# Edge step of the GNN kernel: the sender rows enter the hidden-layer PSUM bank by tensor-engine transposes ahead of the accumulating matmuls

A Trainium2 kernel in raw Bass, reviewed for correctness before it was run.

## The reference

~~~python
import numpy as np
import jax
import jax.numpy as jnp
def _softmax(x, axis=-1):
    return jax.nn.softmax(x, axis=axis)
def _gelu(x):
    return jax.nn.gelu(x, approximate=True)
def _silu(x):
    return jax.nn.silu(x)
def _sigmoid(x):
    return jax.nn.sigmoid(x)
def _layernorm(x, axis=-1, eps=1e-05):
    m = jnp.mean(x, axis=axis, keepdims=True)
    v = jnp.var(x, axis=axis, keepdims=True)
    return (x - m) / jnp.sqrt(v + eps)
def _scatter_add(tgt, idx, src, axis=0):
    return tgt.at[idx].add(src)
def _segment_sum(src, seg, n):
    return jax.ops.segment_sum(src, seg, n)
kernel_name = 'mk_gnn_preln_d2_gnn_r8_d6076e'
def setup_inputs(seed: int=0):
    np.random.seed(seed)
    _w = jnp.asarray
    def _rec_inputs():
        import jax
        import jax.numpy as jnp
        _gk = jax.random.key(seed)
        x = -0.0009044 + 1 * jax.random.normal(jax.random.fold_in(_gk, 1), (12500, 16), jnp.float32)
        src = jax.random.randint(jax.random.fold_in(_gk, 2), (400000,), 0, 12500, jnp.int32)
        dst = jax.random.randint(jax.random.fold_in(_gk, 3), (400000,), 0, 12500, jnp.int32)
        _o = jnp.argsort(dst, stable=True)
        src = src[_o]
        dst = dst[_o]
        edge_attr_8 = -0.00019784 + 0.999804 * jax.random.normal(jax.random.fold_in(_gk, 12), (400000, 8), jnp.float32)
        return (x, src, dst, edge_attr_8)
    x, src, dst, edge_attr_8 = _rec_inputs()
    def _L0_gnn_setup():
        import jax, jax.numpy as jnp
        import numpy as np
        N_NODES = 12500
        key = jax.random.key(seed)
        k1, k2, k3 = jax.random.split(key, 3)
        features = jax.random.normal(k1, (N_NODES, 16), dtype=jnp.float32)
        src = jax.random.randint(k2, (625000,), 0, N_NODES, dtype=jnp.int64)
        dst = jax.random.randint(k3, (625000,), 0, N_NODES, dtype=jnp.int64)
        return {'features': features, 'src': src, 'dst': dst}
    _L0_gnn_all = _L0_gnn_setup()
    _L0_gnn_in = {k: v for k, v in _L0_gnn_all.items() if k in ()}
    del _L0_gnn_all
    def _L1_gnn_setup():
        import jax, jax.numpy as jnp
        import numpy as np
        N = 6250
        E = 100000
        S = 2
        D_NODE_IN, D_EDGE_IN, D, H, D_OUT = (16, 8, 64, 64, 16)
        LN_EPS = 1e-05
        def _mlp(x, w0, b0, w1, b1):
            return jax.nn.silu(x @ w0 + b0) @ w1 + b1
        def _ln(x, g, b):
            m = jnp.mean(x, axis=-1, keepdims=True)
            v = jnp.var(x, axis=-1, keepdims=True)
            return (x - m) * jax.lax.rsqrt(v + LN_EPS) * g + b
        key = jax.random.key(seed)
        ks = iter(jax.random.split(key, 40))
        p = lambda shape: jax.random.normal(next(ks), shape, dtype=jnp.float32) * 0.1
        inp = {'node_feat': jax.random.normal(next(ks), (N, D_NODE_IN), dtype=jnp.float32), 'edge_feat': jax.random.normal(next(ks), (E, D_EDGE_IN), dtype=jnp.float32), 'senders': jax.random.randint(next(ks), (E,), 0, N, dtype=jnp.int32), 'receivers': jax.random.randint(next(ks), (E,), 0, N, dtype=jnp.int32), 'node_enc_w0': p((D_NODE_IN, H)), 'node_enc_b0': p((H,)), 'node_enc_w1': p((H, D)), 'node_enc_b1': p((D,)), 'node_enc_g': jnp.ones((D,), jnp.float32), 'node_enc_beta': jnp.zeros((D,), jnp.float32), 'edge_enc_w0': p((D_EDGE_IN, H)), 'edge_enc_b0': p((H,)), 'edge_enc_w1': p((H, D)), 'edge_enc_b1': p((D,)), 'edge_enc_g': jnp.ones((D,), jnp.float32), 'edge_enc_beta': jnp.zeros((D,), jnp.float32), 'edge_blk_w0': p((S, 3 * D, H)), 'edge_blk_b0': p((S, H)), 'edge_blk_w1': p((S, H, D)), 'edge_blk_b1': p((S, D)), 'edge_blk_g': jnp.ones((S, D), jnp.float32), 'edge_blk_beta': jnp.zeros((S, D), jnp.float32), 'node_blk_w0': p((S, 2 * D, H)), 'node_blk_b0': p((S, H)), 'node_blk_w1': p((S, H, D)), 'node_blk_b1': p((S, D)), 'node_blk_g': jnp.ones((S, D), jnp.float32), 'node_blk_beta': jnp.zeros((S, D), jnp.float32), 'dec_w0': p((D, H)), 'dec_b0': p((H,)), 'dec_w1': p((H, D_OUT)), 'dec_b1': p((D_OUT,))}
        return inp
    _L1_gnn_all = _L1_gnn_setup()
    _L1_gnn_in = {k: v for k, v in _L1_gnn_all.items() if k in ('node_enc_w0', 'node_enc_b0', 'node_enc_w1', 'node_enc_b1', 'node_enc_g', 'node_enc_beta', 'edge_enc_w0', 'edge_enc_b0', 'edge_enc_w1', 'edge_enc_b1', 'edge_enc_g', 'edge_enc_beta', 'edge_blk_w0', 'edge_blk_b0', 'edge_blk_w1', 'edge_blk_b1', 'edge_blk_g', 'edge_blk_beta', 'node_blk_w0', 'node_blk_b0', 'node_blk_w1', 'node_blk_b1', 'node_blk_g', 'node_blk_beta', 'dec_w0', 'dec_b0', 'dec_w1', 'dec_b1')}
    del _L1_gnn_all
    return {'x': x, 'src': src, 'dst': dst, 'edge_attr_8': edge_attr_8, 'L1_gnn_node_enc_w0': _L1_gnn_in['node_enc_w0'], 'L1_gnn_node_enc_b0': _L1_gnn_in['node_enc_b0'], 'L1_gnn_node_enc_w1': _L1_gnn_in['node_enc_w1'], 'L1_gnn_node_enc_b1': _L1_gnn_in['node_enc_b1'], 'L1_gnn_node_enc_g': _L1_gnn_in['node_enc_g'], 'L1_gnn_node_enc_beta': _L1_gnn_in['node_enc_beta'], 'L1_gnn_edge_enc_w0': _L1_gnn_in['edge_enc_w0'], 'L1_gnn_edge_enc_b0': _L1_gnn_in['edge_enc_b0'], 'L1_gnn_edge_enc_w1': _L1_gnn_in['edge_enc_w1'], 'L1_gnn_edge_enc_b1': _L1_gnn_in['edge_enc_b1'], 'L1_gnn_edge_enc_g': _L1_gnn_in['edge_enc_g'], 'L1_gnn_edge_enc_beta': _L1_gnn_in['edge_enc_beta'], 'L1_gnn_edge_blk_w0': _L1_gnn_in['edge_blk_w0'], 'L1_gnn_edge_blk_b0': _L1_gnn_in['edge_blk_b0'], 'L1_gnn_edge_blk_w1': _L1_gnn_in['edge_blk_w1'], 'L1_gnn_edge_blk_b1': _L1_gnn_in['edge_blk_b1'], 'L1_gnn_edge_blk_g': _L1_gnn_in['edge_blk_g'], 'L1_gnn_edge_blk_beta': _L1_gnn_in['edge_blk_beta'], 'L1_gnn_node_blk_w0': _L1_gnn_in['node_blk_w0'], 'L1_gnn_node_blk_b0': _L1_gnn_in['node_blk_b0'], 'L1_gnn_node_blk_w1': _L1_gnn_in['node_blk_w1'], 'L1_gnn_node_blk_b1': _L1_gnn_in['node_blk_b1'], 'L1_gnn_node_blk_g': _L1_gnn_in['node_blk_g'], 'L1_gnn_node_blk_beta': _L1_gnn_in['node_blk_beta'], 'L1_gnn_dec_w0': _L1_gnn_in['dec_w0'], 'L1_gnn_dec_b0': _L1_gnn_in['dec_b0'], 'L1_gnn_dec_w1': _L1_gnn_in['dec_w1'], 'L1_gnn_dec_b1': _L1_gnn_in['dec_b1']}
def reference(x, src, dst, edge_attr_8, L1_gnn_node_enc_w0, L1_gnn_node_enc_b0, L1_gnn_node_enc_w1, L1_gnn_node_enc_b1, L1_gnn_node_enc_g, L1_gnn_node_enc_beta, L1_gnn_edge_enc_w0, L1_gnn_edge_enc_b0, L1_gnn_edge_enc_w1, L1_gnn_edge_enc_b1, L1_gnn_edge_enc_g, L1_gnn_edge_enc_beta, L1_gnn_edge_blk_w0, L1_gnn_edge_blk_b0, L1_gnn_edge_blk_w1, L1_gnn_edge_blk_b1, L1_gnn_edge_blk_g, L1_gnn_edge_blk_beta, L1_gnn_node_blk_w0, L1_gnn_node_blk_b0, L1_gnn_node_blk_w1, L1_gnn_node_blk_b1, L1_gnn_node_blk_g, L1_gnn_node_blk_beta, L1_gnn_dec_w0, L1_gnn_dec_b0, L1_gnn_dec_w1, L1_gnn_dec_b1):
    import jax
    import jax.numpy as jnp
    def _L0_gnn_ref(features, src, dst):
        import jax, jax.numpy as jnp
        import numpy as np
        N_NODES = 12500
        n = features.shape[0]
        ones = jnp.ones(src.shape[0], dtype=features.dtype)
        out_deg = jnp.zeros(n, dtype=features.dtype).at[src].add(ones)
        out_deg = jnp.clip(out_deg, 1.0, None)
        in_deg = jnp.zeros(n, dtype=features.dtype).at[dst].add(ones)
        in_deg = jnp.clip(in_deg, 1.0, None)
        x = features * (out_deg ** (-0.5))[:, None]
        agg = jnp.zeros_like(features).at[dst].add(x[src])
        return agg * (in_deg ** (-0.5))[:, None]
    def _L1_gnn_ref(node_feat, edge_feat, senders, receivers, node_enc_w0, node_enc_b0, node_enc_w1, node_enc_b1, node_enc_g, node_enc_beta, edge_enc_w0, edge_enc_b0, edge_enc_w1, edge_enc_b1, edge_enc_g, edge_enc_beta, edge_blk_w0, edge_blk_b0, edge_blk_w1, edge_blk_b1, edge_blk_g, edge_blk_beta, node_blk_w0, node_blk_b0, node_blk_w1, node_blk_b1, node_blk_g, node_blk_beta, dec_w0, dec_b0, dec_w1, dec_b1):
        import jax, jax.numpy as jnp
        import numpy as np
        N = 6250
        E = 100000
        S = 2
        D_NODE_IN, D_EDGE_IN, D, H, D_OUT = (16, 8, 64, 64, 16)
        LN_EPS = 1e-05
        def _mlp(x, w0, b0, w1, b1):
            return jax.nn.silu(x @ w0 + b0) @ w1 + b1
        def _ln(x, g, b):
            m = jnp.mean(x, axis=-1, keepdims=True)
            v = jnp.var(x, axis=-1, keepdims=True)
            return (x - m) * jax.lax.rsqrt(v + LN_EPS) * g + b
        num_nodes = node_feat.shape[0]
        n = _ln(_mlp(node_feat, node_enc_w0, node_enc_b0, node_enc_w1, node_enc_b1), node_enc_g, node_enc_beta)
        e = _ln(_mlp(edge_feat, edge_enc_w0, edge_enc_b0, edge_enc_w1, edge_enc_b1), edge_enc_g, edge_enc_beta)
        for s in range(S):
            ce = jnp.concatenate([e, n[senders], n[receivers]], axis=-1)
            e = e + _ln(_mlp(ce, edge_blk_w0[s], edge_blk_b0[s], edge_blk_w1[s], edge_blk_b1[s]), edge_blk_g[s], edge_blk_beta[s])
            agg = jax.ops.segment_sum(e.astype(jnp.float32), receivers, num_segments=num_nodes)
            cn = jnp.concatenate([n, agg.astype(n.dtype)], axis=-1)
            n = n + _ln(_mlp(cn, node_blk_w0[s], node_blk_b0[s], node_blk_w1[s], node_blk_b1[s]), node_blk_g[s], node_blk_beta[s])
        return _mlp(n, dec_w0, dec_b0, dec_w1, dec_b1)
    h = jnp.maximum(_layernorm(x, axis=-1), 0.0)
    x = x + _L0_gnn_ref(h, src, dst)
    h = jnp.maximum(_layernorm(x, axis=-1), 0.0)
    x = x + _L1_gnn_ref(h, edge_attr_8, src, dst, L1_gnn_node_enc_w0, L1_gnn_node_enc_b0, L1_gnn_node_enc_w1, L1_gnn_node_enc_b1, L1_gnn_node_enc_g, L1_gnn_node_enc_beta, L1_gnn_edge_enc_w0, L1_gnn_edge_enc_b0, L1_gnn_edge_enc_w1, L1_gnn_edge_enc_b1, L1_gnn_edge_enc_g, L1_gnn_edge_enc_beta, L1_gnn_edge_blk_w0, L1_gnn_edge_blk_b0, L1_gnn_edge_blk_w1, L1_gnn_edge_blk_b1, L1_gnn_edge_blk_g, L1_gnn_edge_blk_beta, L1_gnn_node_blk_w0, L1_gnn_node_blk_b0, L1_gnn_node_blk_w1, L1_gnn_node_blk_b1, L1_gnn_node_blk_g, L1_gnn_node_blk_beta, L1_gnn_dec_w0, L1_gnn_dec_b0, L1_gnn_dec_w1, L1_gnn_dec_b1)
    return x
_drawn_inputs = setup_inputs
def setup_inputs(seed=0):
    import zlib
    import numpy as np
    out = dict(_drawn_inputs(seed))
    spreads = {'L1_gnn_node_enc_g': (1.0, 0.2),
     'L1_gnn_node_enc_beta': (0.0, 0.1),
     'L1_gnn_edge_enc_g': (1.0, 0.2),
     'L1_gnn_edge_enc_beta': (0.0, 0.1),
     'L1_gnn_edge_blk_g': (1.0, 0.2),
     'L1_gnn_edge_blk_beta': (0.0, 0.1),
     'L1_gnn_node_blk_g': (1.0, 0.2),
     'L1_gnn_node_blk_beta': (0.0, 0.1)}
    factors = {'L1_gnn_node_blk_b0': 47.755, 'L1_gnn_node_blk_b1': 32.799, 'L1_gnn_dec_b0': 2.767}
    for name, (base, spread) in spreads.items():
        noise = np.random.default_rng([zlib.crc32(name.encode()), seed]).standard_normal(out[name].shape)
        drawn = base * np.exp(spread * noise) if base else spread * noise
        out[name] = jnp.asarray(drawn.astype(out[name].dtype))
    for name, factor in factors.items():
        out[name] = (out[name] * factor).astype(out[name].dtype)
    return out
~~~

## The kernel before

This version passed the check below.

Parts that the change does not touch are left out, as marked.

~~~python
from contextlib import ExitStack, contextmanager
import concourse.bass as bass
from concourse import mybir
ALU = mybir.AluOpType
ACT = mybir.ActivationFunctionType
AX_X = mybir.AxisListType.X
F32 = mybir.dt.float32
BF16 = mybir.dt.bfloat16
I32 = mybir.dt.int32
U32 = mybir.dt.uint32
P = 128
N_NODES, N_EDGES, X_DIM, E_DIM, D, OUT_DIM, STEPS = 12500, 400000, 16, 8, 64, 16, 2
TILES = 4
CHUNK = TILES * P
ROUND = 2 * CHUNK
WIN = 64
HALF = 6656
NODES = 2 * HALF
HI = NODES // P
NT = HALF // 512
PAD_NODE = N_NODES
PAD_DST = 20000
XROW = 64
XG = 32
DEG_ROW = XROW + X_DIM
LAST_BASE = WIN * (-(-N_NODES // WIN))
BLOCK_E = P * P
QUAD = 4
FAST_ROUNDS = QUAD * -(-N_EDGES // (QUAD * ROUND))
FAST_BLOCKS = -(-FAST_ROUNDS * ROUND // BLOCK_E)
WINDOWS = -(-N_NODES // WIN)
SLOT_CHUNKS = -(-N_EDGES // CHUNK) + WINDOWS
MAX_BLOCKS = -(-SLOT_CHUNKS * CHUNK // BLOCK_E)
SLOTS = MAX_BLOCKS * BLOCK_E
MAX_ROUNDS = SLOTS // ROUND
EPS = 1e-5
VEC = ["edge_enc", "edge_blk0", "edge_blk1", "node_enc", "node_blk0", "node_blk1"]
EDGE_MLPS = ["edge_enc", "edge_blk0", "edge_blk1"]
# ... lines 39 to 41 left out
NVEC = DEC_B0 + 1
@contextmanager
def semaphores(nc, tag):
    made = []
    def sem(name):
        made.append(nc.alloc_semaphore(name=tag + name))
# ... lines 48 to 51 left out
class Slot:
# ... lines 53 to 62 left out
    @property
    def half(self):
        return self.b % 2
def wait(eng, sem, slot, per=1):
    if slot.exists():
        eng.wait_ge(sem, slot.n * per + per)
def landed(eng, sems, slot, per=16):
    if slot.exists():
        eng.wait_ge(sems[slot.b], slot.m * per + per)
# ... lines 72 to 85 left out
def gnn_kernel(nc, x, src, dst, edge_attr, w, out):
    with ExitStack() as ctx:
        def sb(name, shape, dt=F32):
            return ctx.enter_context(nc.sbuf_tensor(name, shape, dt))
        def dram(name, shape, dt=F32):
            return nc.dram_tensor(name, shape, dt, kind="Internal").ap()
# ... lines 92 to 136 left out
        with ExitStack() as c1:
# ... lines 138 to 145 left out
            chunk_i = c1.enter_context(nc.sbuf_tensor("chunk_i", [P, n_full + 1, CHUNK], I32))
            chunk_f = c1.enter_context(nc.sbuf_tensor("chunk_f", [P, n_full + 1, CHUNK], F32))
            rest_i = c1.enter_context(nc.sbuf_tensor("rest_i", [1, n_rest], I32))
            rest_f = c1.enter_context(nc.sbuf_tensor("rest_f", [1, n_rest], F32))
            low = c1.enter_context(nc.sbuf_tensor("low", [P, n_full + 2], F32))
            high = c1.enter_context(nc.sbuf_tensor("high", [P, n_full + 2], F32))
            far = c1.enter_context(nc.sbuf_tensor("far", [P, 1], F32))
            first_f = c1.enter_context(nc.sbuf_tensor("first_f", [P, n_full + 2], F32))
            count_f = c1.enter_context(nc.sbuf_tensor("count_f", [1, 3], F32))
            sqx = c1.enter_context(nc.sbuf_tensor("sqx", [P, HI, X_DIM], F32))
            red = c1.enter_context(nc.sbuf_tensor("red_x", [P, HI], F32))
            rinv = c1.enter_context(nc.sbuf_tensor("rinv_x", [P, HI], F32))
            full = N_NODES // P
            far_ps = c1.enter_context(nc.psum_tensor("far_ps", [P, 512], F32))
            iota_i = c1.enter_context(nc.sbuf_tensor("iota_i", [P, P], I32))
            iota_p = c1.enter_context(nc.sbuf_tensor("iota_p", [P, 1], I32))
            tmp = c1.enter_context(nc.sbuf_tensor("tmp", [P, P], F32))
            hi_p = c1.enter_context(nc.sbuf_tensor("hi_p", [P, 1], F32))
            pad_s = c1.enter_context(nc.sbuf_tensor("pad_s", [P, 1024], I32))
            pad_t = c1.enter_context(nc.sbuf_tensor("pad_t", [P, 1024], I32))
            pad_a = c1.enter_context(nc.sbuf_tensor("pad_a", [P, 8 * 1024], F32))
            vm_ps = c1.enter_context(nc.psum_tensor("vm_ps", [P, 512], F32))
            row_ps = c1.enter_context(nc.psum_tensor("row_ps", [P, 512], F32))
            aw_ps = c1.enter_context(nc.psum_tensor("aw_ps", [P, 512], F32))
            fix_ps = c1.enter_context(nc.psum_tensor("fix_ps", [P, 512], F32))
            aw_raw = [c1.enter_context(nc.sbuf_tensor(f"aw_raw{s}", [D, D], F32)) for s in range(STEPS)]
            part_bf = c1.enter_context(nc.sbuf_tensor("part_bf", [P, 3 * D], BF16))
            rest_b = c1.enter_context(nc.sbuf_tensor("rest_b", [P, 3 * D], F32))
            ones_d = c1.enter_context(nc.sbuf_tensor("ones_d", [D, P], F32))
            diag = [c1.enter_context(nc.sbuf_tensor(f"diag{k}", [D, D], F32)) for k in range(3)]
            carry = [c1.enter_context(nc.sbuf_tensor(f"carry{s}", [D, XROW + XG], F32)) for s in range(STEPS)]
            zero_list = [enc_w0, nenc_w0, dec_w0, *w1.values(), *ew0, *nw0]
            with nc.Block() as block:
                @block.sync
                def _(sp):
# ... lines 181 to 188 left out
                    sp.dma_start(x1[0:N_NODES - full * P, full, :], x[full * P:, :]).then_inc(s_x, 16)
                    def load(t, ap, slow=False):
                        sp.dma_start(t, ap, allow_slow_non_contiguous=slow).then_inc(s_ld, 16)
                        n_ld[0] += 1
# ... lines 193 to 347 left out
                def _(pe):
                    pe.wait_ge(s_far, 1)
                    nc.tensor.matmul(far_ps[0:1, 0:P], far[:, 0:1], ident[:, :], start=True, stop=True).then_inc(s_far_row, 1)
                    pe.wait_ge(s_ld, 16 * n_ld[0])
                    nc.tensor.matmul(vm_ps[:, 0:NVEC], mean_w[:, :], vecs[:, :], start=True, stop=True).then_inc(s_vm, 1)
# ... lines 353 to 358 left out
                    nc.tensor.matmul(fix_ps[:, 0:1], ew0[1][:, :], vecs[:, c:c + 1], start=True, stop=True).then_inc(s_rows, 1)
        sort_by_window(nc, src, dst, edge_attr, src_d, dst_d, attr_d, base_d, count_sb, row_f, part_f, ident)
        edge_lists(nc, src_d, dst_d, base_d, local_d, lists_d, base_sb, deg, row_bf, ident, count_sb)
        scaled_senders(nc, hx, deg, xg_d)
        first_layer(nc, lists_d, attr_d, xg_d, edge_d, base_sb, agg, enc_w0, w1["edge_enc"], b1_parts[:, 0, :, :].rearrange("p j d -> p (j d)"), one_bf, sum_g, ident,
                    row_f, vecs, eps_c, count_sb)
        vv = dict(nc=nc, agg=agg, node=node, x1=x1, vecs=vecs, mean_w=mean_w, ident=ident, eps_c=eps_c,
                  ps_d=ps_d, pr_d=pr_d)
        node_phase(**vv, mlp="node_enc", w_in=nenc_w0, w_mid=w1["node_enc"], proj=proj_w[0], first=True)
        for s in range(STEPS):
            edge_step(nc, lists_d, local_d, edge_d, ps_d, pr_d, base_sb, agg, ew0[s], w1[f"edge_blk{s}"], b1_parts[:, s + 1, :, :].rearrange("p j d -> p (j d)"), one_bf,
                      ident, row_f, part64, vecs, eps_c, f"edge_blk{s}", s < STEPS - 1, count_sb)
            node_phase(**vv, mlp=f"node_blk{s}", w_in=nw0[s], w_mid=w1[f"node_blk{s}"], w_agg=agg_w[s],
                       proj=proj_w[s + 1] if s < STEPS - 1 else None,
                       dec=(dec_w0, dec_w1, dec_b1, out) if s == STEPS - 1 else None)
def sort_by_window(nc, src, dst, edge_attr, src_d, dst_d, attr_d, base_d, count_sb, row_f, part_f, ident):
    with ExitStack() as ctx:
        def sb(name, shape, dt=F32):
            return ctx.enter_context(nc.sbuf_tensor("so_" + name, shape, dt))
        def ps(name):
            return ctx.enter_context(nc.psum_tensor("so_ps_" + name, [P, 512], F32))
        sem = ctx.enter_context(semaphores(nc, "so_"))
        W = 2 * P
        N_TILES = N_EDGES // P
        FILL = 8
# ... lines 384 to 407 left out
        with nc.Block() as block:
            @block.sync
            def _(sp):
                sort = sp.value_load(count_sb[0:1, 0:1], min_val=0, max_val=1)
                with sp.If(sort > 0):
# ... lines 413 to 430 left out
                    with sp.Fori(1, N_TILES) as t:
                        body(t, False)
                    sp.wait_ge(fills, 3 * FILL * 16)
                    sp.wait_ge(base_out, 16)
# ... lines 435 to 460 left out
            def _(pe):
                sort = pe.value_load(count_sb[0:1, 0:1], min_val=0, max_val=1)
                with pe.If(sort > 0):
                    pe.wait_ge(dstep, 4)
                    def count(t, first):
                        pe.wait_ge(onehot_ok, t + 1)
                        for q in range(2):
                            ins = nc.tensor.matmul(size_ps[:, q:q + 1], onehot[:, P * q:P * q + P], ones[:, 0:1],
                                                   start=first and q == 0, stop=False, skip_group_check=True)
                        ins.then_inc(binned, 1)
                    count(0, True)
                    with pe.Fori(1, N_TILES) as t:
                        count(t, False)
                    pe.wait_ge(sized, 1)
                    nc.tensor.matmul(start_ps[:, 0:1], before[:, :], size_f[:, 0:1], start=True, stop=True)
                    nc.tensor.matmul(start_ps[:, 1:2], before[:, :], size_f[:, 1:2], start=True, stop=False)
                    nc.tensor.matmul(start_ps[:, 1:2], ones[:, :], size_f[:, 0:1], start=False, stop=True).then_inc(started, 1)
                    pe.wait_ge(curs_ok, 1)
                    for q in range(2):
                        nc.tensor.matmul(rank_ps[0:1, P * q:P * q + P], start[:, q:q + 1], ident[:, :], start=True, stop=True)
                    for half in range(2):
                        c = slice(MAX_ROUNDS * half, MAX_ROUNDS * half + MAX_ROUNDS)
                        for q in range(2):
                            ins = nc.tensor.matmul(base_ps[half][0:1, 0:MAX_ROUNDS], ones[:, 0:1], begun[q][:, c],
                                                   start=q == 0, stop=q == 1)
                    ins.then_inc(started, 1)
                    def rank(t):
                        pe.wait_ge(onehot_ok, t + (N_TILES + 1))
                        nc.tensor.matmul(rank_ps[:, 0:W], before[:, :], onehot[:, :], start=True, stop=False)
                        nc.tensor.matmul(rank_ps[:, 0:W], ones[0:1, :], cursor[:, :], start=False, stop=True)
                        nc.tensor.matmul(more_ps[0:1, 0:W], ones[:, 0:1], onehot[:, :], start=True, stop=True).then_inc(ranked, 1)
                    rank(0)
# ... lines 493 to 495 left out
            def _(dve):
                v = nc.vector
                sort = dve.value_load(count_sb[0:1, 0:1], min_val=0, max_val=1)
                with dve.If(sort > 0):
# ... lines 500 to 528 left out
                    step(v.tensor_scalar(cursor[:, :], rank_ps[0:1, 0:W], float(CHUNK), None, ALU.mult))
                    for half in range(2):
                        step(v.tensor_scalar(base_f[:, MAX_ROUNDS * half:MAX_ROUNDS * half + MAX_ROUNDS],
                                             base_ps[half][0:1, 0:MAX_ROUNDS], float(WIN), float(-WIN), ALU.mult, ALU.add))
                    v.tensor_scalar(base[:, :], base_f[:, :], float(LAST_BASE), None, ALU.min).then_inc(based, 1)
                    def place(t, first):
# ... lines 535 to 551 left out
                    with dve.Fori(1, N_TILES) as t:
                        place(t, False)
def edge_lists(nc, src_d, dst_d, base_d, local_d, lists_d, base_sb, deg, row_bf, ident, count_sb):
    with ExitStack() as ctx:
        def sb(name, shape, dt=F32):
            return ctx.enter_context(nc.sbuf_tensor("el_" + name, shape, dt))
# ... lines 558 to 570 left out
        GT = 16
        NHI = -(-(N_NODES + 1) // P)
# ... lines 573 to 576 left out
        t_ps = ctx.enter_context(nc.psum_tensor("el_tps", [P, 512], F32))
        d_ps = ctx.enter_context(nc.psum_tensor("el_dps", [P, 512], F32))
# ... lines 579 to 582 left out
        G = P // GT
        with nc.Block() as block:
# ... lines 585 to 667 left out
            def _(pe):
                pe.wait_ge(zero_ok, 3)
                nc.tensor.matmul(d_ps[:, 0:NHI], zeros[:, :], zeros[:, 0:NHI], start=True, stop=False, skip_group_check=True)
                def body(k):
                    pe.wait_ge(rows_f, k + 1)
                    if not (isinstance(k, int) and k == 0):
                        pe.wait_ge(idx_ok, k * 3)
                        pe.wait_ge(lists_ok, k)
                    nc.tensor.transpose(t_ps[:, 0:P], srow_f[:, :], ident[:, :])
                    nc.tensor.transpose(t_ps[:, P:2 * P], local_f[:, :], ident[:, :]).then_inc(tr_done, 1)
                    for g in range(G):
                        pe.wait_ge(onehots, k * G + (g + 1))
                        for j in range(GT):
                            ins = nc.tensor.matmul(d_ps[:, 0:NHI], one_lo[g % 2][:, :, j], one_hi[g % 2][:, :, j],
                                                   start=False, stop=False, skip_group_check=True)
                        ins.then_inc(hist, 1)
                blocks = load_count(pe, count_sb, "blocks")
                body(0)
                with pe.Fori(1, blocks) as k:
                    body(k)
                nc.tensor.matmul(d_ps[:, 0:NHI], zeros[:, :], zeros[:, 0:NHI], start=False, stop=True,
                                 skip_group_check=True).then_inc(deg_ok, 1)
def norm_rows(nc, dve_step, act_step, h, t_in, sq, red, rinv, eps_c, n, var_ok=None):
    v = nc.vector
# ... lines 692 to 705 left out
def scaled_senders(nc, hx, deg, xg_d):
    with ExitStack() as ctx:
        def sb(name, shape, dt=F32):
            return ctx.enter_context(nc.sbuf_tensor("ss_" + name, shape, dt))
# ... lines 710 to 737 left out
def first_layer(nc, lists_d, attr_d, xg_d, edge_d, base_sb, agg, enc_w0, w_mid, b1_parts, one_bf, sum_g, ident, row_f, vecs, eps_c, count_sb):
    with ExitStack() as ctx:
        def sb(name, shape, dt=F32):
            return ctx.enter_context(nc.sbuf_tensor("fl_" + name, shape, dt))
        def many(k, name, shape, dt=F32):
            return [sb(f"{name}{i}", shape, dt) for i in range(k)]
        def ps(name):
            return ctx.enter_context(nc.psum_tensor("fl_" + name, [P, 512], F32))
# ... lines 746 to 756 left out
        at_ps, agg_ps, t_ps, keys = ps("atps"), ps("aggps"), ps("tps"), ps("keys")
        h_ps, y_ps = ([ps(f"{k}{i}") for i in range(2)] for k in ("hps", "yps"))
        list_in, attr_in, g_in, e_out = ([sem(f"{k}{i}") for i in range(QUAD)] for k in ("list_in", "attr_in", "g_in", "e_out"))
        passed = sem("passed")
        zeroed, turned_in, attr_ok, pre, h_ok, y_ok, sq_ok, red_ok, sd_ok, r_ok, t_ok, turned, e_ok, oh_ok, sum_ok, one_added, added = (
# ... lines 762 to 765 left out
        with nc.Block() as block:
            @block.sync
            def _(sp):
# ... lines 769 to 772 left out
                def body(n):
                    landed(sp, g_in, n.back(4), 128)
                    held(sp, passed)
                    wait(sp, oh_ok, n.back(4))
# ... lines 777 to 783 left out
                for k in range(4, 0, -1):
                    landed(sp, e_out, last.back(k))
                    held(sp, passed)
            @block.gpsimd
            def _(pool):
                def body(n):
                    landed(pool, list_in, n)
                    wait(pool, sum_ok, n.back(4))
                    held(pool, passed)
                    for j in range(8):
                        pool.indirect_dma_start(
                            out=gx[n.b][:, j % TILES, j // TILES, D:], out_offset=None, in_=xg_d,
                            in_offset=bass.IndirectOffsetOnAxis(ap=lst[n.b][:, j:j + 1].bitcast(U32), axis=0),
                        ).then_inc(g_in[n.b], 16)
                rounds(pool, body, count_sb)
            @block.tensor
            def _(pe):
                def second(n):
# ... lines 802 to 804 left out
                    wait(pe, t_ok, n.back(2))
                    nc.tensor.matmul(y_ps[n.half][:, :], one_bf[:, :], b1_parts, start=True, stop=False)
                    for i in range(TILES):
                        ins = nc.tensor.matmul(y_ps[n.half][:, P * i:P * i + P], h[n.half][:, P * i:P * i + P], w_mid[:, :],
                                               start=False, stop=i == TILES - 1)
                    ins.then_inc(y_ok, 1)
                def encode(n):
# ... lines 812 to 814 left out
                    for i in range(TILES):
                        ins = nc.tensor.matmul(h_ps[n.half][:, P * i:P * i + P], enc_w0[:, i, :], attr_t[n.half][:, :],
                                               start=True, stop=True)
                    ins.then_inc(pre, 1)
                def turn_in(n):
                    landed(pe, attr_in, n)
                    held(pe, passed)
                    nc.tensor.transpose(at_ps[0:64, 0:P], attr[n.b][:, :, :].rearrange("p j c -> p (j c)"),
                                        ident[:, :]).then_inc(turned_in, 1)
                def sums(n):
                    if not n.exists():
                        return
                    wait(pe, t_ok, n)
                    wait(pe, added, n.back(1))
                    landed(pe, g_in, n, 128)
                    for c in range(2):
                        to = agg_ps[0:XROW + XG, WIN * c:WIN * c + WIN]
# ... lines 832 to 835 left out
                def turn(n):
# ... lines 837 to 839 left out
                    for i in range(TILES):
                        for c in range(2):
                            ins = nc.tensor.matmul(t_ps[64 * c:64 * c + 64, P * i:P * i + P], gx[n.b][:, i, c, 0:D],
                                                   ident[:, :], start=True, stop=True)
                    ins.then_inc(turned, 1)
                def body(n):
# ... lines 846 to 859 left out
            def _(act):
# ... lines 861 to 863 left out
                def scale(n):
                    if not n.exists():
                        return
                    wait(act, y_ok, n)
                    nc.scalar.activation(sq[:, :, :], y_ps[n.half][:, :].rearrange("p (j d) -> p j d", d=D),
                                         ACT.Square).then_inc(sq_ok, 1)
                    wait(act, red_ok, n)
                    nc.scalar.activation(sd[:, :], red[:, :], ACT.Sqrt, bias=eps_c[:, 0:1], scale=1.0 / D).then_inc(sd_ok, 1)
                def silu(n):
# ... lines 873 to 876 left out
                    wait(act, y_ok, n.back(2))
                    nc.scalar.activation(h[n.half][:, :], h_ps[n.half][:, :], ACT.Silu, bias=col("b0")).then_inc(h_ok, 1)
                    warm(ACT.Sqrt)
                def body(n):
# ... lines 881 to 887 left out
            def _(dve):
                v = nc.vector
                def attr_copy(n):
                    wait(dve, turned_in, n)
                    wait(dve, pre, n.back(2))
                    v.tensor_copy(attr_t[n.half][:, :], at_ps[0:64, 0:P]).then_inc(attr_ok, 1)
                def one_hots(n):
                    if not n.exists():
                        return
                    landed(dve, list_in, n)
                    v.tensor_tensor(ohb[n.b][:, :, :], keys[:, 0:WIN].rearrange("p (j w) -> p j w", j=1).broadcast_to([P, 8, WIN]),
                                    lst[n.b][:, 8:16].bitcast(F32).rearrange("p (j w) -> p j w", w=1).broadcast_to([P, 8, WIN]),
                                    ALU.is_equal).then_inc(oh_ok, 1)
                def normed(n):
# ... lines 902 to 907 left out
                    wait(dve, r_ok, n)
                    v.tensor_tensor(gx[n.b][:, :, :, 0:D], y_ps[n.half][:, :].rearrange("p (i c d) -> p i c d", c=2, d=D),
                                    rs[:, :].rearrange("p (i c d) -> p i c d", c=2, d=1).broadcast_to([P, TILES, 2, D]),
                                    ALU.mult).then_inc(t_ok, 1)
# ... lines 912 to 923 left out
                def finish(n):
                    if not n.exists():
                        return
                    wait(dve, turned, n)
                    landed(dve, e_out, n.back(4))
                    v.tensor_scalar(e[n.b][:, :], t_ps[:, :], col("g"), col("beta"), ALU.mult, ALU.add).then_inc(e_ok, 1)
                def body(n):
# ... lines 931 to 947 left out
def edge_step(nc, lists_d, local_d, edge_d, ps_d, pr_d, base_sb, agg, w_in, w_mid, b1_parts, one_bf, ident, row_f, part64,
              vecs, eps_c, mlp, keep, count_sb):
    with ExitStack() as ctx:
        tag = mlp + "_"
        def sb(name, shape, dt=F32):
            return ctx.enter_context(nc.sbuf_tensor(tag + name, shape, dt))
        def many(k, name, shape, dt=F32):
            return [sb(f"{name}{i}", shape, dt) for i in range(k)]
        def ps(name):
            return ctx.enter_context(nc.psum_tensor(tag + name, [P, 512], F32))
        sem = ctx.enter_context(semaphores(nc, tag))
        lst = many(QUAD, "lst", [P, 16], I32)
        dlb = many(QUAD, "dlb", [P, CHUNK], BF16)
        win = many(QUAD, "win", [P, P])
        g = many(QUAD, "g", [P, TILES, P])
        e = many(QUAD, "e", [P, CHUNK])
        new = many(QUAD, "new", [P, CHUNK])
        t = many(QUAD, "t", [P, TILES, 2, D])
        ohb = many(QUAD, "ohb", [P, 8, WIN])
        oha = many(2, "oha", [P, CHUNK])
        h = many(2, "h", [P, CHUNK])
        sq = sb("sq", [P, 8, D])
        red, sd, rs = (sb(k, [P, 8]) for k in ("red", "sd", "rs"))
        idle = sb("idle", [P, 2])
        h_ps, y_ps, t_ps = ([ps(f"{k}{i}") for i in range(2)] for k in ("hps", "yps", "tps"))
        agg_ps, keys = ps("aggps"), ps("keys")
        list_in, dlb_in, win_in, g_in, e_in, e_out = (
            [sem(f"{k}{i}") for i in range(QUAD)] for k in ("list_in", "dlb_in", "win_in", "g_in", "e_in", "e_out"))
        passed = sem("passed")
        zeroed, pre, h_ok, y_ok, sq_ok, red_ok, sd_ok, r_ok, t_ok, turned, new_ok, oha_ok, ohb_ok, sum_ok, one_added, added = (
# ... lines 978 to 981 left out
        with nc.Block() as block:
            @block.sync
            def _(sp):
# ... lines 985 to 988 left out
                def indices(n):
                    landed(sp, g_in, n.back(4), 128)
                    held(sp, passed)
                    wait(sp, ohb_ok, n.back(4))
                    sp.dma_start(lst[n.b][:, :], lists_d[bass.ds(n.n, 1)].rearrange("a p c -> (a p) c")).then_inc(list_in[n.b], 16)
                def operands(n):
# ... lines 995 to 1001 left out
                    for c in range(2):
                        q = slice(64 * c, 64 * c + 64)
                        sp.dma_start(win[n.b][q, q], pr_d[bass.ds(at[c], WIN), :]).then_inc(win_in[n.b], 16)
                    if keep:
                        wait(sp, new_ok, n.back(4))
# ... lines 1007 to 1018 left out
                if keep:
                    for k in (4, 3, 2, 1):
                        landed(sp, e_out, last.back(k))
                        held(sp, passed)
            @block.gpsimd
            def _(pool):
                def body(n):
                    landed(pool, list_in, n)
                    wait(pool, pre, n.back(4))
                    held(pool, passed)
                    for j in range(8):
                        c, i = j // TILES, j % TILES
                        pool.indirect_dma_start(
                            out=g[n.b][:, i, 64 * c:64 * c + 64], out_offset=None, in_=ps_d,
                            in_offset=bass.IndirectOffsetOnAxis(ap=lst[n.b][:, j:j + 1].bitcast(U32), axis=0),
                        ).then_inc(g_in[n.b], 16)
                rounds(pool, body, count_sb)
            @block.tensor
            def _(pe):
                def sums(n):
                    if not n.exists():
                        return
                    wait(pe, t_ok, n)
                    wait(pe, added, n.back(1))
                    for c in range(2):
                        for i in range(TILES):
                            ins = nc.tensor.matmul(agg_ps[0:D, WIN * c:WIN * c + WIN], t[n.b][:, i, c, :],
                                                   ohb[n.b][:, TILES * c + i, :], start=i == 0, stop=i == TILES - 1)
                    ins.then_inc(sum_ok, 1)
                def turn(n):
                    if not (keep and n.exists()):
                        return
                    wait(pe, new_ok, n.back(2))
                    for i in range(TILES):
                        ins = nc.tensor.transpose(t_ps[n.half][:, P * i:P * i + P], t[n.b][:, i, :, :].rearrange("p c d -> p (c d)"),
                                                  ident[:, :])
                    ins.then_inc(turned, 1)
                def second(n):
                    if not n.exists():
                        return
                    wait(pe, h_ok, n)
                    wait(pe, t_ok, n.back(2))
                    nc.tensor.matmul(y_ps[n.half][:, :], one_bf[:, :], b1_parts, start=True, stop=False)
                    for i in range(TILES):
                        ins = nc.tensor.matmul(y_ps[n.half][:, P * i:P * i + P], h[n.half][:, P * i:P * i + P], w_mid[:, :],
                                               start=False, stop=i == TILES - 1)
                    ins.then_inc(y_ok, 1)
                def body(n):
                    sums(n.back(3))
                    turn(n.back(3))
                    second(n.back(1))
                    landed(pe, win_in, n, 32)
                    wait(pe, oha_ok, n)
                    nc.tensor.matmul(h_ps[n.half][:, :], win[n.b][:, :], oha[n.half][:, :], start=True, stop=False)
                    landed(pe, e_in, n)
                    nc.tensor.matmul(h_ps[n.half][:, :], w_in[:, :], e[n.b][:, :], start=False, stop=False)
                    landed(pe, g_in, n, 128)
                    for i in range(TILES):
                        ins = nc.tensor.matmul(h_ps[n.half][:, P * i:P * i + P], g[n.b][:, i, :], ident[:, :], start=False,
                                               stop=i == TILES - 1)
                    ins.then_inc(pre, 1)
                last = rounds(pe, body, count_sb, 2)
                for k in (3, 2, 1):
                    sums(last.back(k))
                    turn(last.back(k))
                    if k == 3:
                        second(last.back(1))
            @block.scalar
            def _(act):
                def warm(func):
                    k = 0 if func == ACT.Silu else 1
                    nc.scalar.activation(idle[:, k:k + 1], eps_c[:, :], func)
                def scale(n):
                    if not n.exists():
                        return
                    wait(act, y_ok, n)
                    nc.scalar.activation(sq[:, :, :], y_ps[n.half][:, :].rearrange("p (j d) -> p j d", d=D),
                                         ACT.Square).then_inc(sq_ok, 1)
                    wait(act, red_ok, n)
                    nc.scalar.activation(sd[:, :], red[:, :], ACT.Sqrt, bias=eps_c[:, 0:1], scale=1.0 / D).then_inc(sd_ok, 1)
                def silu(n):
                    warm(ACT.Silu)
                    wait(act, pre, n)
                    wait(act, y_ok, n.back(2))
                    nc.scalar.activation(h[n.half][:, :], h_ps[n.half][:, :], ACT.Silu, bias=col("b0")).then_inc(h_ok, 1)
                    warm(ACT.Sqrt)
                def body(n):
                    scale(n.back(1))
                    silu(n)
                last = rounds(act, body, count_sb, 2)
                scale(last.back(1))
            @block.vector
            def _(dve):
                v = nc.vector
                def one_hots(n):
                    landed(dve, dlb_in, n, 32)
                    wait(dve, pre, n.back(2))
                    v.tensor_tensor(oha[n.half][:, :], dlb[n.b][:, :], keys[:, WIN:WIN + 1].broadcast_to([P, CHUNK]),
                                    ALU.is_equal).then_inc(oha_ok, 1)
                    landed(dve, list_in, n)
                    v.tensor_tensor(ohb[n.b][:, :, :], keys[:, 0:WIN].rearrange("p (j w) -> p j w", j=1).broadcast_to([P, 8, WIN]),
                                    lst[n.b][:, 8:16].bitcast(F32).rearrange("p (j w) -> p j w", w=1).broadcast_to([P, 8, WIN]),
                                    ALU.is_equal).then_inc(ohb_ok, 1)
                def normed(n):
                    if not n.exists():
# ... lines 1124 to 1128 left out
                    wait(dve, r_ok, n)
                    v.tensor_tensor(t[n.b][:, :, :, :].rearrange("p i c d -> p (i c) d"), y_ps[n.half][:, :].rearrange("p (j d) -> p j d", d=D),
                                    rs[:, :].rearrange("p (j d) -> p j d", d=1).broadcast_to([P, 8, D]), ALU.mult).then_inc(t_ok, 1)
                def add_sums(n):
# ... lines 1133 to 1143 left out
                def finish(n):
                    if not (keep and n.exists()):
                        return
                    wait(dve, turned, n)
                    landed(dve, e_out, n.back(4))
                    v.scalar_tensor_tensor(new[n.b][:, :], t_ps[n.half][:, :], col("g"), e[n.b][:, :], ALU.mult, ALU.add).then_inc(new_ok, 1)
                def body(n):
                    one_hots(n)
# ... lines 1152 to 1154 left out
                for b in range(QUAD):
                    v.memset(win[b][:, :], 0.0)
                v.tensor_copy(keys[:, 0:WIN], row_f[:, 0:WIN])
                v.tensor_copy(keys[:, WIN:WIN + 1], part64[:, :]).then_inc(zeroed, 1)
# ... lines 1159 to 1166 left out
def node_phase(nc, agg, node, x1, vecs, mean_w, ident, eps_c, ps_d, pr_d, mlp, w_in, w_mid, proj, first=False, w_agg=None,
               dec=None):
    with ExitStack() as ctx:
        tag = mlp + "_"
        def sb(name, shape, dt=F32):
            return ctx.enter_context(nc.sbuf_tensor(tag + name, shape, dt))
        def ps(name):
            return ctx.enter_context(nc.psum_tensor(tag + name, [P, 512], F32))
# ... lines 1175 to 1182 left out
        res = [sb(f"res{i}", [P, 4, OUT_DIM]) for i in range(2)]
        h_ps, var_ps, r_ps, a_ps = ps("hps"), ps("varps"), ps("rps"), ps("aps")
        y_ps = [ps("yps0"), ps("yps1")]
        o_ps = [ps("ops0"), ps("ops1")]
# ... lines 1187 to 1202 left out
        AG = HI // 8
        with nc.Block() as block:
            @block.tensor
            def _(pe):
                if first:
                    for k in range(AG):
                        if k >= 2:
                            pe.wait_ge(a_taken, k - 1)
                        for i in range(8):
                            hi = 8 * k + i
                            ins = nc.tensor.matmul(o_ps[k % 2][:, 32 * i:32 * i + 32], agg[XROW:XROW + XG, P * hi:P * hi + P],
                                                   ident[XROW:XROW + XG, XROW:XROW + XG], start=True, stop=True)
                        ins.then_inc(a_ok, 1)
                    pe.wait_ge(norm_ok, 1)
                def spread_out(k):
# ... lines 1218 to 1220 left out
                    for i in range(TILES):
                        ins = nc.tensor.matmul(r_ps[:, P * i:P * i + P], rs_x[:, 2 * i:2 * i + 2, :].rearrange(
                            "p c d -> p (c d)"), ident[:, :], start=True, stop=True)
                    ins.then_inc(spread, 1)
                def tail(k):
# ... lines 1226 to 1244 left out
                for k in range(NT):
                    c = slice(512 * k, 512 * k + 512)
                    if first:
                        if k:
                            pe.wait_ge(turned_sb, k)
                        for q in range(4):
                            ins = nc.tensor.transpose(a_ps[0:32, P * q:P * q + P],
                                                      hn[:, 4 * k + q, :, :].rearrange("p a c -> p (a c)"), ident[:, :])
                        ins.then_inc(turned, 1)
                        pe.wait_ge(turned_sb, k + 1)
                        if k:
                            pe.wait_ge(h_ok, k)
                        nc.tensor.matmul(h_ps[:, :], w_in[:, :], ht[:, :], start=True, stop=True).then_inc(pre, 1)
                    else:
                        if k:
                            pe.wait_ge(h_ok, k)
                        nc.tensor.matmul(h_ps[:, :], w_in[:, :], node[:, c], start=True, stop=False)
                        for q in range(2):
                            ins = nc.tensor.matmul(h_ps[64 * q:64 * q + 64, :], w_agg[:, :],
                                                   agg[0:XROW + XG, HALF * q + 512 * k:HALF * q + 512 * k + 512],
                                                   start=False, stop=True)
                        ins.then_inc(pre, 1)
                    if k:
# ... lines 1268 to 1355 left out
            def _(act):
# ... lines 1357 to 1366 left out
                for k in range(NT):
# ... lines 1368 to 1370 left out
                    if k:
                        act.wait_ge(y_ok, k)
                    nc.scalar.activation(h[:, :], h_ps[:, :], ACT.Silu, bias=col("b0")).then_inc(h_ok, 1)
                    if not first:
                        nc.scalar.activation(node[:, c], node[:, c], ACT.Identity, bias=col("beta")).then_inc(nb_ok, 1)
# ... lines 1376 to 1415 left out
_W = ["node_enc", "edge_enc", "edge_blk", "node_blk"]
_WNAMES = [f"{k}_{p}" for k in _W for p in ("w0", "b0", "w1", "b1", "g", "beta")] + ["dec_w0", "dec_b0", "dec_w1", "dec_b1"]
_INS = ["x", "src", "dst", "edge_attr_8"] + ["L1_gnn_" + k for k in _WNAMES]
def kernel(**inputs):
    import numpy as np
    import concourse.bacc as bacc
    from concourse.bass_utils import run_bass_kernel_spmd
    nc = bacc.Bacc("TRN2", target_bir_lowering=False, num_devices=1)
    arrays, aps = {}, {}
    for name in _INS:
        a = np.ascontiguousarray(inputs[name])
        arrays[f"in_{name}"] = a
        aps[name] = nc.dram_tensor(f"in_{name}", a.shape, mybir.dt.from_np(a.dtype), kind="ExternalInput").ap()
    out = nc.dram_tensor("out_nodes", (N_NODES, OUT_DIM), F32, kind="ExternalOutput").ap()
# ... lines 1430 to 1433 left out
~~~

## The change

The hidden pre-activation of each edge round is the sum of three terms in one PSUM bank: the gathered sender projections turned to feature-major, the receiver window times its one-hot, and the edge features times `w_in`. The change turns the four gathered sender tiles with `nc.tensor.transpose` instead of fp32 matmuls against the identity, since transpose mode is cheaper for fp32. The transposes run first and lay the sender term into `h_ps`. The window matmul and the `w_in` matmul then accumulate on top with `start=False`, and the last one signals `pre`.

~~~diff
--- before.py
+++ after.py
@@ -1066,17 +1066,18 @@
                 def body(n):
                     sums(n.back(3))
                     turn(n.back(3))
                     second(n.back(1))
+                    landed(pe, g_in, n, 128)
+                    for i in range(TILES):
+                        nc.tensor.transpose(h_ps[n.half][:, P * i:P * i + P], g[n.b][:, i, :], ident[:, :])
                     landed(pe, win_in, n, 32)
                     wait(pe, oha_ok, n)
-                    nc.tensor.matmul(h_ps[n.half][:, :], win[n.b][:, :], oha[n.half][:, :], start=True, stop=False)
+                    nc.tensor.matmul(h_ps[n.half][:, :], win[n.b][:, :], oha[n.half][:, :], start=False, stop=False,
+                                     skip_group_check=True)
                     landed(pe, e_in, n)
-                    nc.tensor.matmul(h_ps[n.half][:, :], w_in[:, :], e[n.b][:, :], start=False, stop=False)
-                    landed(pe, g_in, n, 128)
-                    for i in range(TILES):
-                        ins = nc.tensor.matmul(h_ps[n.half][:, P * i:P * i + P], g[n.b][:, i, :], ident[:, :], start=False,
-                                               stop=i == TILES - 1)
+                    ins = nc.tensor.matmul(h_ps[n.half][:, :], w_in[:, :], e[n.b][:, :], start=False, stop=True,
+                                           skip_group_check=True)
                     ins.then_inc(pre, 1)
                 last = rounds(pe, body, count_sb, 2)
                 for k in (3, 2, 1):
                     sums(last.back(k))
~~~

## The check

The check is the build for the chip, then a run in the instruction-level simulator with its race detector on. The run must end, and the outputs must be finite and agree with the reference within bounds. The ways it can end:

A. it passes
B. a data race: two accesses to the same memory (SBUF, PSUM or DRAM) that nothing orders, a PSUM bank conflict among them
C. a semaphore race: a wait that different increments can meet, or an increment or clear that is not ordered with a wait and can change what the wait sees
D. deadlock or hang: instructions wait on each other for ever, whether the build finds the cycle, the simulator stops, or the run times out
E. NaN or inf turns up in an output or on the way
F. wrong values: finite, but they differ from the reference by more than the check allows
G. a read of memory that was never written or still holds another tile's data, or an access out of bounds
H. the build refuses the kernel: no space, an operand or instruction that the hardware rules do not allow, or a check of the builder such as low-precision accumulation
I. the chip stops the program with an error

## The review, before the run

**Accumulation in `h_ps` (least trusted).** The old order opened the bank once. `win` × `oha` wrote all 512 columns with `start=True`, and everything after it, the four 128-column identity matmuls included, used `start=False`.

The new order begins with four `nc.tensor.transpose(h_ps[n.half][:, P * i:P * i + P], g[n.b][:, i, :], ident[:, :])`. Each is a complete write of its own with no accumulate argument. `t_ps` is overwritten by transposes every second round without being cleared, so a transpose must start its own group.

By the Trainium skill's PSUM page, a starting write clears the written-bits of the whole 2 KiB bank on the quadrants it writes. It then sets them only for its own columns, and leaves the data in place. `h_ps[n.half]` is `[P, 512]` fp32, exactly one bank, and each transpose covers all four quadrants.

Tracing one round:
- Transpose 0 sets the bits of columns 0–127.
- Transpose 1 clears the bank and sets 128–255.
- Transpose 2 clears it and sets 256–383.
- Transpose 3 clears it and sets 384–511.

At the end all four tiles hold the right data, but only columns 384–511 have their bits set.

The matmul of `win[n.b]` with `start=False` then covers 0–511. It adds on 384–511 and overwrites 0–383, which sets their bits. The `w_in` matmul adds everywhere. Tiles 0, 1 and 2 therefore lose the sender projection, and only tile 3 has all three terms. If a transpose set no bits at all, tile 3 would lose it too.

`skip_group_check=True` silences the group check and does not alter the bits. Elsewhere the kernel respects the rule: `size_ps` uses `start=first and q == 0`, and `second` opens `y_ps` with one full-bank matmul before its four slices.

**Size of the error.** Three of four tiles means about 75% of edges, in both steps, for both window halves. `ps_d` carries `n[senders]` through its block of `edge_blk_w0`, one of three inputs to the MLP. The layer norm does not remove the loss. The wrong edge values are summed over about 32 edges per node into `agg` and reach the output through `node_phase`. All values stay finite, because stale bytes are overwritten and never added.

**Reuse of `h_ps[n.half]`.** Its last reader is `silu(n-2)`. Before the transposes, PE runs `second(n.back(1))`, which waits on `h_ok` for n-1, and ACT is in order. The earlier write is safe for n = 0, 1, 2 and onward.

**`g`.** `landed(pe, g_in, n, 128)` still precedes the first read, at eight DMAs of 16. Pool refills `g[n.b]` after `wait(pool, pre, n.back(4))`. `pre` now rides on the `w_in` matmul, which PE finishes after the transposes.

**`win`, `oha`, `e`.** Each keeps its wait directly before its matmul, and all of PE's reads precede the `pre` increment.

**Counts.** There is still one `pre` per round, on the last instruction, and no wait value changes.

**Deadlock.** PE now waits for `g_in` before `win_in`, `oha_ok` and `e_in`. PE signals nothing between these waits in either version, so no new cycle arises. `g_in` for n depends on `list_in` for n and `pre` for n-4.

**Shapes and dtypes.** `g[n.b][:, i, :]` is `[128, 128]` fp32, the output is fp32 `[128, 128]` within one bank, and `ident` is fp32. `turn` uses the same form. `g` is filled in both 64-column halves by the eight gathers, so there is no unwritten read.

**Remaining doubt.** If the simulator cleared bits only on the written columns, the sums would be right and the kernel would pass.

Chances: A 0.12, B 0.02, C 0.01, D 0.01, E 0.02, F 0.77, G 0.01, H 0.03, I 0.01.

Forecast: F

## The result

The version gave wrong values.

~~~text
output 0 (12500, 16): relative error 1.125e-01 (under 2e-2 is asked for); farthest at (5914, 13): 0.7134369611740112 for 1.4819003343582153
~~~

## Why

**The fault.** The change opens `h_ps[n.half]` with four separate transposes and then accumulates over the whole bank:

`nc.tensor.transpose(h_ps[n.half][:, P * i:P * i + P], g[n.b][:, i, :], ident[:, :])`

`nc.tensor.matmul(h_ps[n.half][:, :], win[n.b][:, :], oha[n.half][:, :], start=False, stop=False, skip_group_check=True)`

`h_ps[n.half]` is `[P, 512]` in fp32, which is 2 KiB per partition, one whole bank. The Trainium skill's PSUM page says that a starting write clears the written-bits of the whole bank on the quadrants it touches and sets only those of its own columns. The data stay.

If each transpose is such a write, the four of one round leave this state:

- i = 0 sets columns 0–127.
- i = 1 clears the bank and sets 128–255.
- i = 2 clears it and sets 256–383.
- i = 3 clears it and sets 384–511.

All four sender tiles are in the bank, but only 384–511 are marked as written. The `win` matmul with `start=False` adds there and overwrites columns 0–383. That overwrite sets their bits, so the `w_in` matmul adds everywhere. Tiles 0 to 2 then lack the sender term.

That is three quarters of the edges of every round, in both calls of `edge_step`. The terms that remain are valid numbers, so the output is finite. The damaged edge values are summed into `agg`, reach the nodes through `node_phase`, and go on to the output. A relative error of 1.125e-01 fits a lost term and not rounding.

**What the build did not catch.** **What the group check did not catch.** `skip_group_check=True` was added to both accumulating matmuls. It silences the check of open groups and has no effect on the bits.

**What has no part in it.** The waits on `g_in`, `win_in`, `oha_ok` and `e_in` still stand before the reads they guard. `pre` is still raised once per round. The operands of the transposes are those of the old identity matmuls.

**Repair.** No repair is shown. The surest is the order of the earlier version, which passed: `win` first with `start=True` over all 512 columns, then `w_in`, then the four identity matmuls with `start=False`.

To keep the sender term first, replace the transposes with matmuls of `g[n.b][:, i, :]` against `ident`, using `start=i == 0`, `stop=False` and `skip_group_check=True` (not run). The first clears the bank once. The other three find clear bits, overwrite and set them. `count` in `sort_by_window` uses this form with `start=first and q == 0`. By the page's rules it cures the fault, but it gives up transpose mode.

Transposes into a bank of their own would need space that `edge_step` lacks as it is laid out. `h_ps`, `y_ps` and `t_ps` take two banks each, and `agg_ps` and `keys` one each, which makes all eight.

**Not settled.** The message gives one total error and one position. It does not tell whether three tiles or all four lost their term; the second would follow if the simulated transposes cleared the bank's bits and set none. The flags that `nc.tensor.transpose` emits for fp32 are not shown either.

## On a chip

Probably yes: the skill's PSUM page says that a starting write clears the bits of the whole bank on trn2 and that a mistake of this kind gives wrong numbers with no error. That an fp32 transpose carries the starting flag is not shown; the page states the clearing outright only for transposes of 1- and 2-byte elements.

## The review in hindsight

The forecast was right. The deciding step was to follow the written-bits through the four transposes of one round, ending in "only columns 384–511 have their bits set", and then to run the `start=False` matmul over all 512 columns. The review also saw that `skip_group_check=True` leaves the bits as they are, and it allowed for the variant in which tile 3 is lost too.

One inference was weaker than stated: "`t_ps` is overwritten by transposes every second round without being cleared, so a transpose must start its own group." Overwriting alone does not prove that the bank's bits are cleared. A transpose that overwrote its columns and set their bits without clearing others would serve `t_ps` just as well, and would have made the new order correct. The closing doubt, clearing limited to the written columns, amounts to the same case.

## What to carry to other kernels

When a write that is not told to accumulate, such as the transposes here, is put in front of matmuls with `start=False`, list the written-bits of the whole bank after each instruction, not only the data. Several starting writes to column slices of one bank, on the same quadrants, leave at most the last slice ready to be added to. Let one matmul clear the bank on every quadrant in use and the rest follow as matmuls with `start=False`. Where a change adds `skip_group_check=True`, work the groups out by hand, because that flag removes a check and changes no bit.
